# A change to a kernel

A Trainium2 kernel in Tile for eight cores. Each change is traced through the code before it is run; then its result is given, and at the end why.

## The inputs

From the reference program:

~~~python
kernel_name = 'mk_flamingo_gated_d1_seqx_r8_f94d82'
~~~

The reference program's inputs, by name, type and shape, before any split over the cores:

~~~text
x: bfloat16 [64, 128, 128]
ctx_1024: bfloat16 [64, 77, 128]
g_xattn: bfloat16 [1]
g_ffn: bfloat16 [1]
L0_xattn_Wk: bfloat16 [128, 128]
L0_xattn_Wq: bfloat16 [128, 128]
L0_xattn_Wv: bfloat16 [128, 128]
L0_ffn_sim_matrix: bfloat16 [128, 16]
L0_ffn_gates: bfloat16 [16]
L0_ffn_q_proj: bfloat16 [16, 128, 128]
L0_ffn_k_proj: bfloat16 [16, 128, 128]
L0_ffn_v_proj: bfloat16 [16, 128, 128]
L0_ffn_o_proj: bfloat16 [16, 128, 128]
~~~

## The kernel

This version passes the check below. Lines that stand in the diff are not repeated here, as marked.

~~~python
import concourse.bass as bass
from concourse import mybir
from contextlib import ExitStack
from concourse.masks import make_identity
from concourse.libnrt import PhysicalAddress, logical_to_physical_core_id
from concourse.replica_groups import get_dma_mask_from_physical
BF = mybir.dt.bfloat16
F32 = mybir.dt.float32
ALU = mybir.AluOpType
ACTF = mybir.ActivationFunctionType
# ... lines 11 to 26 stand in the diff
def kernel(tc, ins, outs):
# ... lines 28 to 33 stand in the diff
        keep = es.enter_context(tc.sbuf_pool(name="keep", bufs=1))
        dr = es.enter_context(tc.tile_pool(name="dram", bufs=1, space=bass.MemoryType.DRAM))
        psm = es.enter_context(tc.psum_pool(name="psm", bufs=5))
# ... lines 37 to 204 stand in the diff
            n = len(bs)
            b0 = bs[0]
            R = range(n)
            psS = small([128, n, CTX], F32, f"psS{p}")
            for i in R:
# ... lines 210 to 322 stand in the diff
            n = len(GROUPS[p])
# ... lines 324 to 341 stand in the diff
            d = state[p]
            n = len(GROUPS[p])
            R = range(n)
            qk = d["qk"]
            psS = small([128, n, 128], F32, f"psS2{p}")
            for i in R:
# ... lines 348 to 393 stand in the diff
            bs = GROUPS[p]
            for arm in tc.SwitchCoreId([ET.Pool, ET.SP], n=128):
                rank = arm.logical % 8
                home = arm.logical - rank
                if rank == 0:
                    if not entry:
                        cc.wait_entry_barrier(synchronizes=[r[:] for r in recv])
                    tot = 0
                    for r in range(1, 8):
# ... lines 403 to 410 stand in the diff
                    dst = PhysicalAddress.from_phys(logical_to_physical_core_id(home, arm.node_id_4), node_id=arm.node_id_4)
                    m = get_dma_mask_from_physical(arm.pa.phys, dst.phys)
                    cc.remote_dma(recv[p][:, rank, :], ob[:].rearrange("t i c -> t (i c)"), remote_sem=cc.sems[p],
                                  pid=dst.pnc, routing_id=dst.rid, dma_engine_mask=m)
            entry.append(p)
        def run(main, *rest):
            for _ in main:
                for g_ in rest:
                    next(g_, None)
        def chain(*gs):
            for g_ in gs:
                for _ in g_:
                    yield
        def drain(*gs):
# ... lines 425 to 437 stand in the diff
        run(chain(qkv(3), oproj(1)), attn(2), F[4], F[4])
        drain(F[4])
        send(0)
        send(1)
        run(chain(qkv(4), oproj(2)), attn(3))
        send(2)
        A4 = attn(4)
        run(oproj(3), A4, A4)
        drain(A4)
        send(3)
        drain(oproj(4))
        send(4)
~~~

## The check

Each version is built for the chip and then run in the instruction-level simulator with its race detector on. The run must end, and the outputs must be finite and agree with the reference within bounds. A version can fail by a data race, a semaphore race, a deadlock, NaN or inf, wrong values, a read of memory that it has not written, or a refusal by the build. The simulator fills memory that was never written with NaN and refuses most reads of bytes that still belong to an earlier tile. Tile gives a tile its slot at its first write; tiles of one tag take their slots in the order in which the code first writes them, while other ready work may be reordered; a deadlock over slots is found when the kernel is built.

## Change 1, to the kernel above

~~~diff
--- before.py
+++ after.py
@@ -11,16 +11,16 @@
 AX = mybir.AxisListType
 ET = mybir.EngineType
 NB = 8
-T = 128
 C = 128
 E = 16
+EP = 8
 CTX = 77
 EPS = 1e-5
 LN2 = 0.6931471805599453
 RS = 1.0 / (128.0 ** 0.5)
 GROUPS = [[0], [1, 2], [3, 4], [5, 6], [7]]
 NG = len(GROUPS)
-WAITS = 8
+VIA_PE = (0, 1)
 def input_shard_spec():
     ax = ("core_a", "core_b", "hbm")
     return {"x": (ax, None, None), "ctx_1024": (ax, None, None)}
@@ -28,6 +28,7 @@
     nc = tc.nc
     out = outs[0]
     x, ctx = ins["x"], ins["ctx_1024"]
+    V_, A_, P_ = nc.vector, nc.scalar, nc.gpsimd
     with ExitStack() as es:
         cp = es.enter_context(tc.sbuf_pool(name="const", bufs=1))
         sb = es.enter_context(tc.sbuf_pool(name="work", bufs=3))
@@ -37,168 +38,99 @@
         pbg = es.enter_context(tc.psum_pool(name="pbg", bufs=1))
         def small(shape, dt, name):
             return psm.tile(shape, dt, name=name, tag="sm")
-        nc.scalar.preload_act_table_set("natural_log_exp_and_others")
-        ident = cp.tile([128, 128], BF, name="ident")
-        make_identity(nc, ident[:])
-        onesf = cp.tile([128, 128], F32, name="onesf")
-        nc.vector.memset(onesf[:], 1.0)
-        lb = cp.tile([128, 1], F32, name="lb")
-        nc.vector.memset(lb[:], 20.0 * LN2)
-        lb12 = cp.tile([128, 1], F32, name="lb12")
-        nc.vector.memset(lb12[:], 12.0 * LN2)
-        xs0 = cp.tile([128, 1, C], BF, name="xs0")
-        xs1 = cp.tile([128, NB - 1, C], BF, name="xs1")
-        cx = cp.tile([CTX, NB, C], BF, name="cx")
-        wq = cp.tile([128, 128], BF, name="wq")
-        wk = cp.tile([128, 128], BF, name="wk")
-        wv = cp.tile([128, 128], BF, name="wv")
-        sim = cp.tile([128, E], BF, name="sim")
-        gts = cp.tile([128, E], BF, name="gts")
-        gx = cp.tile([128, 1], BF, name="gx")
-        gf = cp.tile([128, 1], BF, name="gf")
-        wts = {n: [cp.tile([128, E // 2, 128], BF, name=f"W{n}{i}") for i in range(2)] for n in "qkvo"}
+        def const(shape, dt, name):
+            return cp.tile(shape, dt, name=name)
+        recv = [keep.tile([128, 8, len(gr) * C], BF, name=f"recv{p}") for p, gr in enumerate(GROUPS)]
+        cc = es.enter_context(tc.collective(replica_groups=[list(range(8))], shared_outs=[r[:] for r in recv], sems=NG))
+        xs0 = const([128, 1, C], BF, "xs0")
+        xs1 = const([128, NB - 1, C], BF, "xs1")
+        cx0 = const([CTX, 1, C], BF, "cx0")
+        cx1 = const([CTX, NB - 1, C], BF, "cx1")
+        wq = const([128, 128], BF, "wq")
+        wk = const([128, 128], BF, "wk")
+        wv = const([128, 128], BF, "wv")
+        sim = const([64, 2, E], BF, "sim")
+        gts = const([128, E], BF, "gts")
+        gx = const([128, 1], BF, "gx")
+        gf = const([128, 1], BF, "gf")
+        wts = {n: [const([128, EP // 2, 2, 128], BF, f"W{n}{i}") for i in range(2)] for n in "qkvo"}
         def xs(b):
             return xs0[:, 0, :] if b == 0 else xs1[:, b - 1, :]
-        xr = x.rearrange("b t c -> t b c")
-        nc.sync.dma_start(out=xs0[:], in_=xr[:, 0:1, :])
-        nc.scalar.dma_start(out=wk[:], in_=ins["L0_xattn_Wk"][:, :])
-        nc.sync.dma_start(out=cx[:], in_=ctx.rearrange("b p c -> p b c"))
-        nc.scalar.dma_start(out=wq[:], in_=ins["L0_xattn_Wq"][:, :])
-        nc.sync.dma_start(out=wv[:], in_=ins["L0_xattn_Wv"][:, :])
-        nc.gpsimd.dma_start(out=gx[:], in_=ins["g_xattn"][:].partition_broadcast(128))
-        nc.gpsimd.dma_start(out=sim[:], in_=ins["L0_ffn_sim_matrix"][:, :])
-        nc.gpsimd.dma_start(out=gts[:], in_=ins["L0_ffn_gates"][:].partition_broadcast(128))
-        nc.gpsimd.dma_start(out=gf[:], in_=ins["g_ffn"][:].partition_broadcast(128))
-        nc.sync.dma_start(out=xs1[:], in_=xr[:, 1:NB, :])
-        for i in range(2):
-            for n_ in "qkv":
-                nc.sync.dma_start(out=wts[n_][i][:], in_=ins[f"L0_ffn_{n_}_proj"][i * 8:i * 8 + 8, :, :].rearrange("e c h -> c e h"))
-        for i in range(2):
-            nc.sync.dma_start(out=wts["o"][i][:], in_=ins["L0_ffn_o_proj"][i * 8:i * 8 + 8, :, :].rearrange("e c h -> c e h"))
-        def wt(n_, e):
-            return wts[n_][e // 8][:, e % 8, :]
-        Sel = cp.tile([128, 4, 128], BF, name="Sel")
-        nc.gpsimd.memset(Sel[:], 0.0)
-        for g_ in range(4):
-            s_ = Sel[32 * g_:32 * g_ + 32]
-            nc.gpsimd.affine_select(out=s_, in_=s_, compare_op=ALU.not_equal, fill=1.0, base=-4 * g_,
-                                    pattern=[[-1, 4], [0, 128]], channel_multiplier=1)
-        recv = [keep.tile([128, 8, len(gr) * C], BF, name=f"recv{p}") for p, gr in enumerate(GROUPS)]
-        cc = es.enter_context(tc.collective(replica_groups=[list(range(8))], shared_outs=[r[:] for r in recv], sems=NG))
-        mv1 = cp.tile([128, NB, 2], F32, name="mv1")
-        rs1 = cp.tile([128, NB], F32, name="rs1")
+        def cx(b):
+            return cx0[:, 0, :] if b == 0 else cx1[:, b - 1, :]
+        def wt(n_, ep, j):
+            return wts[n_][ep // 4][:, ep % 4, j, :]
+        ident = const([128, 128], BF, "ident")
+        ones = const([64, 64], F32, "ones")
+        lb = const([128, 1], F32, "lb")
+        lb12 = const([128, 1], F32, "lb12")
+        Sel = const([128, 2, 2, 64], BF, "Sel")
+        mv1 = const([128, NB, 2], F32, "mv1")
+        rs1 = const([128, NB], F32, "rs1")
         xc = [keep.tile([128, C], F32, name=f"xc{b}") for b in range(NB)]
-        def stats1(lo, hi, eng):
+        rq = const([128, 6], F32, "rq")
+        rqm = const([128, 2], F32, "rqm")
+        wqc = const([128, 128], BF, "wqc")
+        AT = const([128, 128], BF, "AT")
+        vm6 = const([128, 6], F32, "vm6")
+        vm = const([128, 2], F32, "vm")
+        wvE = const([128, C + 1], BF, "wvE")
+        sn = const([64, 2, E], BF, "sn")
+        sg = const([128, E], F32, "sg")
+        sq = const([64, 2, E], F32, "sq")
+        rn = const([64, E], F32, "rn")
+        tgx = const([128, 1], F32, "tgx")
+        tgf = const([128, 1], F32, "tgf")
+        xT, cT, G, V = {}, {}, {}, {}
+        def stats1(lo, hi):
             for b in range(lo, hi):
                 st = sb.tile([128, 6], F32, name=f"st1_{b}", tag="st1")
-                nc.vector.bn_stats(out=st[:], in_=xs(b))
-                nc.vector.bn_aggr(out=mv1[:, b, :], in_=st[:])
-                nc.gpsimd.tensor_scalar(out=xc[b][:], in0=xs(b), scalar1=mv1[:, b, 0:1], scalar2=None, op0=ALU.subtract)
+                V_.bn_stats(out=st[:], in_=xs(b))
+                V_.bn_aggr(out=mv1[:, b, :], in_=st[:])
+                P_.tensor_scalar(out=xc[b][:], in0=xs(b), scalar1=mv1[:, b, 0:1], scalar2=None, op0=ALU.subtract)
+        def scale1(lo, hi):
             r = rs1[:, lo:hi]
-            nc.vector.tensor_scalar(out=r, in0=mv1[:, lo:hi, 1], scalar1=EPS, scalar2=128.0, op0=ALU.add, op1=ALU.mult)
-            nc.scalar.activation(out=r, in_=r, func=ACTF.Ln)
-            nc.scalar.activation(out=r, in_=r, func=ACTF.Exp, scale=-0.5)
-        xT = {}
-        def transpose_x(bs, name):
+            V_.tensor_scalar(out=r, in0=mv1[:, lo:hi, 1], scalar1=EPS, scalar2=128.0, op0=ALU.add, op1=ALU.mult)
+            A_.activation(out=r, in_=r, func=ACTF.Ln)
+            A_.activation(out=r, in_=r, func=ACTF.Exp, scale=-0.5)
+        def tr_x(bs, name):
             ps = small([128, len(bs), 128], BF, "psX" + name)
             for i, b in enumerate(bs):
                 nc.tensor.transpose(out=ps[:, i, :], in_=xs(b), identity=ident[:])
-            t_ = cp.tile([128, len(bs), 128], BF, name="xT" + name)
-            nc.scalar.copy(out=t_[:], in_=ps[:])
+            t_ = const([128, len(bs), 128], BF, "xT" + name)
+            A_.copy(out=t_[:], in_=ps[:])
             for i, b in enumerate(bs):
                 xT[b] = t_[:, i, :]
-        cT, G, V = {}, {}, {}
-        def transpose_ctx(bs, name):
+        def tr_ctx(bs, name):
             ps = small([128, len(bs), CTX + 1], BF, "psC" + name)
             for i, b in enumerate(bs):
-                nc.tensor.transpose(out=ps[:, i, 0:CTX], in_=cx[:, b, :], identity=ident[0:CTX, 0:CTX])
-            t_ = cp.tile([128, len(bs), CTX], BF, name="cT" + name)
-            nc.scalar.copy(out=t_[:], in_=ps[:, :, 0:CTX])
+                nc.tensor.transpose(out=ps[:, i, 0:CTX], in_=cx(b), identity=ident[0:CTX, 0:CTX])
+            t_ = const([128, len(bs), CTX], BF, "cT" + name)
+            A_.copy(out=t_[:], in_=ps[:, :, 0:CTX])
             for i, b in enumerate(bs):
                 cT[b] = t_[:, i, :]
             return t_
-        def keys(t_, bs, name):
-            g = cp.tile([128, len(bs), CTX], BF, name="G" + name)
-            for lo in range(0, len(bs), 4):
-                n = min(4, len(bs) - lo)
-                ps = small([128, n, CTX], F32, f"psG{name}{lo}")
-                nc.tensor.matmul(ps[:], lhsT=AT[:], rhs=t_[:, lo:lo + n, :], start=True, stop=True)
-                nc.scalar.copy(out=g[:, lo:lo + n, :], in_=ps[:])
-            for i, b in enumerate(bs):
-                G[b] = g[:, i, :]
+        def keys(t_, bs, lo, hi, name):
+            n = hi - lo
+            g = const([128, n, CTX], BF, "G" + name)
+            ps = small([128, n, CTX], F32, f"psG{name}")
+            nc.tensor.matmul(ps[:], lhsT=AT[:], rhs=t_[:, lo:hi, :], start=True, stop=True)
+            A_.copy(out=g[:], in_=ps[:])
+            for i in range(n):
+                G[bs[lo + i]] = g[:, i, :]
         def values(bs, name):
             ps = small([CTX, len(bs), C + 1], F32, "psV" + name)
             for i, b in enumerate(bs):
                 nc.tensor.matmul(ps[:, i, :], lhsT=cT[b], rhs=wvE[:], start=True, stop=True)
-            v = cp.tile([CTX, len(bs), C + 1], BF, name="V" + name)
-            nc.scalar.mul(out=v[:], in_=ps[:], mul=tgx[0:CTX, 0:1])
+            v = const([CTX, len(bs), C + 1], BF, "V" + name)
+            A_.mul(out=v[:], in_=ps[:], mul=tgx[0:CTX, 0:1])
             for i, b in enumerate(bs):
                 V[b] = v[:, i, :]
-        stats1(0, 1, None)
-        transpose_x([0], "0")
-        rq = cp.tile([128, 6], F32, name="rq")
-        rqm = cp.tile([128, 2], F32, name="rqm")
-        nc.vector.bn_stats(out=rq[:], in_=wq[:])
-        nc.vector.bn_aggr(out=rqm[:], in_=rq[:])
-        wqc = cp.tile([128, 128], BF, name="wqc")
-        nc.vector.tensor_scalar(out=wqc[:], in0=wq[:], scalar1=rqm[:, 0:1], scalar2=None, op0=ALU.subtract)
-        psA = small([128, 128], F32, "psA")
-        nc.tensor.matmul(psA[:], lhsT=wk[:], rhs=wqc[:], start=True, stop=True)
-        AT = cp.tile([128, 128], BF, name="AT")
-        nc.vector.tensor_copy(out=AT[:], in_=psA[:])
-        t0 = transpose_ctx([0], "0")
-        keys(t0, [0], "0")
-        def tanh(src, name):
-            t_ = cp.tile([128, 1], F32, name=name)
-            nc.scalar.activation(out=t_[:], in_=src[:], func=ACTF.Exp, scale=2.0)
-            nc.vector.tensor_scalar(out=t_[:], in0=t_[:], scalar1=1.0, scalar2=None, op0=ALU.add)
-            nc.vector.reciprocal(out=t_[:], in_=t_[:])
-            nc.vector.tensor_scalar(out=t_[:], in0=t_[:], scalar1=-2.0, scalar2=1.0, op0=ALU.mult, op1=ALU.add)
-            return t_
-        tgx = tanh(gx, "tgx")
-        psW = small([128, 128], BF, "psW")
-        nc.tensor.transpose(out=psW[:], in_=wv[:], identity=ident[:])
-        vm6 = cp.tile([128, 6], F32, name="vm6")
-        vm = cp.tile([128, 2], F32, name="vm")
-        nc.vector.bn_stats(out=vm6[:], in_=psW[:])
-        nc.vector.bn_aggr(out=vm[:], in_=vm6[:])
-        wvE = cp.tile([128, C + 1], BF, name="wvE")
-        nc.vector.tensor_scalar(out=wvE[:, 0:C], in0=psW[:], scalar1=vm[:, 0:1], scalar2=None, op0=ALU.subtract)
-        nc.vector.tensor_copy(out=wvE[:, C:C + 1], in_=vm[:, 0:1])
-        values([0], "0")
+        def tanh_tail(t_):
+            V_.tensor_scalar(out=t_[:], in0=t_[:], scalar1=1.0, scalar2=None, op0=ALU.add)
+            V_.reciprocal(out=t_[:], in_=t_[:])
+            V_.tensor_scalar(out=t_[:], in0=t_[:], scalar1=-2.0, scalar2=1.0, op0=ALU.mult, op1=ALU.add)
         state = [dict() for _ in range(NG)]
-        def setup_rest():
-            transpose_x(list(range(1, 5)), "1")
-            t1 = transpose_ctx(list(range(1, NB)), "1")
-            stats1(1, NB, None)
-            yield
-            keys(t1, list(range(1, NB)), "1")
-            yield
-            values([1, 2], "1")
-            transpose_x(list(range(5, NB)), "2")
-            yield
-            values([3, 4], "2")
-            yield
-            values([5, 6], "3")
-            values([7], "4")
-            yield
-        sn = cp.tile([128, E], BF, name="sn")
-        sg = cp.tile([128, E], F32, name="sg")
-        tgf = []
-        def setup_router():
-            sq = cp.tile([128, E], F32, name="sq")
-            nc.vector.tensor_tensor(out=sq[:], in0=sim[:], in1=sim[:], op=ALU.mult)
-            psN = small([128, E], F32, "psN")
-            nc.tensor.matmul(psN[:], lhsT=onesf[:], rhs=sq[:], start=True, stop=True)
-            rn = cp.tile([128, E], F32, name="rn")
-            nc.vector.tensor_scalar(out=rn[:], in0=psN[:], scalar1=1e-24, scalar2=None, op0=ALU.max)
-            nc.scalar.activation(out=rn[:], in_=rn[:], func=ACTF.Ln, scale=2.0 ** 24)
-            nc.scalar.activation(out=rn[:], in_=rn[:], func=ACTF.Exp, scale=-0.5, bias=lb12[:, 0:1])
-            nc.vector.scalar_tensor_tensor(out=sn[:], in0=sim[:], scalar=RS, in1=rn[:], op0=ALU.mult, op1=ALU.mult)
-            nc.scalar.activation(out=sg[:], in_=gts[:], func=ACTF.Exp, scale=-1.0)
-            nc.vector.tensor_scalar(out=sg[:], in0=sg[:], scalar1=1.0, scalar2=None, op0=ALU.add)
-            nc.vector.reciprocal(out=sg[:], in_=sg[:])
-            tgf.append(tanh(gf, "tgf"))
         def front(p):
             d = state[p]
             bs = GROUPS[p]
@@ -210,113 +142,137 @@
                 nc.tensor.matmul(psS[:, i, :], lhsT=xT[bs[i]], rhs=G[bs[i]], start=True, stop=True)
             yield
             nb = sb.tile([128, n], F32, name=f"nb{p}", tag="nb")
-            nc.vector.tensor_reduce(out=nb[:], in_=psS[:], axis=AX.X, op=ALU.max, negate=True)
-            nc.vector.tensor_tensor(out=nb[:], in0=nb[:], in1=rs1[:, b0:b0 + n], op=ALU.mult)
+            V_.tensor_reduce(out=nb[:], in_=psS[:], axis=AX.X, op=ALU.max, negate=True)
+            V_.tensor_tensor(out=nb[:], in0=nb[:], in1=rs1[:, b0:b0 + n], op=ALU.mult)
             yield
             P = sb.tile([128, n, CTX], BF, name=f"P{p}", tag="P")
             al = sb.tile([128, n], F32, name=f"al{p}", tag="al")
             for i in R:
-                nc.scalar.activation(out=P[:, i, :], in_=psS[:, i, :], func=ACTF.Exp, scale=rs1[:, b0 + i:b0 + i + 1], bias=nb[:, i:i + 1], accum_out=al[:, i:i + 1])
+                A_.activation(out=P[:, i, :], in_=psS[:, i, :], func=ACTF.Exp, scale=rs1[:, b0 + i:b0 + i + 1], bias=nb[:, i:i + 1], accum_out=al[:, i:i + 1])
             yield
             psP = small([CTX, n, 128], BF, f"psP{p}")
             for i in R:
                 nc.tensor.transpose(out=psP[:, i, :], in_=P[:, i, :], identity=ident[:])
-            nc.vector.reciprocal(out=al[:], in_=al[:])
+            V_.reciprocal(out=al[:], in_=al[:])
             yield
             PT = sb.tile([CTX, n, 128], BF, name=f"PT{p}", tag="PT")
-            nc.scalar.copy(out=PT[:], in_=psP[:])
+            A_.copy(out=PT[:], in_=psP[:])
             yield
             psAt = small([128, n, C + 1], F32, f"psAt{p}")
             for i in R:
                 nc.tensor.matmul(psAt[:, i, :], lhsT=PT[:, i, :], rhs=V[bs[i]], start=True, stop=True)
             yield
             x1c = keep.tile([128, n, C], BF, name=f"x1c{p}")
-            m1 = sb.tile([128, n], F32, name=f"m1_{p}", tag="m1_")
-            for i in R:
-                nc.vector.scalar_tensor_tensor(out=x1c[:, i, :], in0=psAt[:, i, 0:C], scalar=al[:, i:i + 1], in1=xc[bs[i]][:], op0=ALU.mult, op1=ALU.add)
-            yield
-            nc.vector.tensor_tensor(out=m1[:], in0=psAt[:, :, C], in1=al[:], op=ALU.mult)
-            nc.vector.tensor_tensor(out=m1[:], in0=m1[:], in1=mv1[:, b0:b0 + n, 0], op=ALU.add)
-            psH = small([128, n, 128], BF, f"psH{p}")
-            for i in R:
-                nc.tensor.transpose(out=psH[:, i, :], in_=x1c[:, i, :], identity=ident[:])
+            for i in R:
+                V_.scalar_tensor_tensor(out=x1c[:, i, :], in0=psAt[:, i, 0:C], scalar=al[:, i:i + 1], in1=xc[bs[i]][:], op0=ALU.mult, op1=ALU.add)
+            yield
+            psH = small([128, 2, n, 128], BF, f"psH{p}")
+            for i in R:
+                for j in range(2):
+                    for s in range(2):
+                        nc.tensor.transpose(out=psH[64 * s:64 * s + 64, j, i, :], in_=x1c[:, i, :].rearrange("t (r j) -> t j r", j=2)[:, j, :], identity=ident[:], tile_position=(0, 64 * s))
             ssq = sb.tile([128, n], F32, name=f"ssq{p}", tag="ssq")
             junk = sb.tile([128, n, C], BF, name=f"junk{p}", tag="junk")
             for i in R:
-                nc.scalar.activation(out=junk[:, i, :], in_=x1c[:, i, :], func=ACTF.Square, accum_out=ssq[:, i:i + 1])
-            yield
-            hT = sb.tile([128, n, 128], BF, name=f"hT{p}", tag="hT")
-            nc.vector.tensor_copy(out=hT[:], in_=psH[:])
-            yield
-            r2 = sb.tile([128, 2, n], F32, name=f"r2{p}", tag=f"r2{p}")
-            nc.vector.tensor_scalar(out=r2[:, 0, :], in0=ssq[:], scalar1=1.0 / C, scalar2=EPS, op0=ALU.mult, op1=ALU.add)
-            nc.vector.tensor_scalar(out=r2[:, 1, :], in0=ssq[:], scalar1=1.0 / C, scalar2=1e-24 / 128.0 * EPS, op0=ALU.mult, op1=ALU.max)
+                A_.activation(out=junk[:, i, :], in_=x1c[:, i, :], func=ACTF.Square, accum_out=ssq[:, i:i + 1])
+            yield
+            hT = sb.tile([128, 2, n, 128], BF, name=f"hT{p}", tag="hT")
+            V_.tensor_copy(out=hT[:], in_=psH[:])
+            yield
+            r2 = keep.tile([128, 2, n], F32, name=f"r2{p}")
+            V_.tensor_scalar(out=r2[:, 1, :], in0=ssq[:], scalar1=1.0 / C, scalar2=1e-24 / 128.0 * EPS, op0=ALU.mult, op1=ALU.max)
+            V_.tensor_scalar(out=r2[:, 0, :], in0=ssq[:], scalar1=1.0 / C, scalar2=EPS, op0=ALU.mult, op1=ALU.add)
             psL = small([128, n, E], F32, f"psL{p}")
             for i in R:
-                nc.tensor.matmul(psL[:, i, :], lhsT=hT[:, i, :], rhs=sn[:], start=True, stop=True)
-            nc.scalar.activation(out=r2[:], in_=r2[:], func=ACTF.Ln, scale=2.0 ** 40)
-            nc.scalar.activation(out=r2[:], in_=r2[:], func=ACTF.Exp, scale=-0.5, bias=lb[:, 0:1])
+                for j in range(2):
+                    nc.tensor.matmul(psL[:, i, :], lhsT=hT[0:64, j, i, :], rhs=sn[:, j, :], start=j == 0, stop=j == 1)
+            A_.activation(out=r2[:], in_=r2[:], func=ACTF.Ln, scale=2.0 ** 40)
+            A_.activation(out=r2[:], in_=r2[:], func=ACTF.Exp, scale=-0.5, bias=lb[:, 0:1])
             yield
             L = sb.tile([128, n, E], F32, name=f"L{p}", tag="L")
             m8 = sb.tile([128, n, 8], F32, name=f"m8{p}", tag="m8")
             for i in R:
-                nc.vector.scalar_tensor_tensor(out=L[:, i, :], in0=psL[:, i, :], scalar=r2[:, 1, i:i + 1], in1=sg[:], op0=ALU.mult, op1=ALU.subtract)
-            for i in R:
-                nc.vector.max(out=m8[:, i, :], in_=L[:, i, :])
+                V_.scalar_tensor_tensor(out=L[:, i, :], in0=psL[:, i, :], scalar=r2[:, 1, i:i + 1], in1=sg[:], op0=ALU.mult, op1=ALU.subtract)
+            for i in R:
+                V_.max(out=m8[:, i, :], in_=L[:, i, :])
             yield
             mp = sb.tile([128, n], F32, name=f"mp{p}", tag="mp")
-            nc.vector.tensor_scalar(out=mp[:], in0=m8[:, :, 0], scalar1=0.0, scalar2=None, op0=ALU.max)
+            V_.tensor_scalar(out=mp[:], in0=m8[:, :, 0], scalar1=0.0, scalar2=None, op0=ALU.max)
+            ex = sb.tile([128, n, E], F32, name=f"ex{p}", tag="ex")
+            for i in R:
+                V_.tensor_scalar(out=ex[:, i, :], in0=L[:, i, :], scalar1=0.0, scalar2=mp[:, i:i + 1], op0=ALU.max, op1=ALU.subtract)
+            A_.activation(out=ex[:], in_=ex[:], func=ACTF.Exp)
+            c4 = sb.tile([128, n], F32, name=f"c4{p}", tag="c4")
+            V_.tensor_scalar(out=c4[:], in0=m8[:, :, 0], scalar1=0.0, scalar2=4.0, op0=ALU.is_gt, op1=ALU.mult)
             thr = sb.tile([128, n], F32, name=f"th{p}", tag="th")
-            nc.vector.scalar_tensor_tensor(out=thr[:], in0=m8[:, :, 0], scalar=0.0, in1=m8[:, :, 1], op0=ALU.is_gt, op1=ALU.add)
-            ex = sb.tile([128, n, E], F32, name=f"ex{p}", tag="ex")
-            nc.vector.scalar_tensor_tensor(out=ex[:], in0=L[:], scalar=0.0, in1=mp[:].unsqueeze(2).to_broadcast([128, n, E]), op0=ALU.max, op1=ALU.subtract)
-            nc.scalar.activation(out=ex[:], in_=ex[:], func=ACTF.Exp)
-            mk = sb.tile([128, n, E], F32, name=f"mk{p}", tag="mk")
-            nc.vector.tensor_tensor(out=mk[:], in0=L[:], in1=thr[:].unsqueeze(2).to_broadcast([128, n, E]), op=ALU.is_ge)
-            nc.vector.scalar_tensor_tensor(out=mk[:], in0=L[:], scalar=0.0, in1=mk[:], op0=ALU.is_gt, op1=ALU.max)
-            yield
-            nc.vector.tensor_tensor(out=ex[:], in0=ex[:], in1=mk[:], op=ALU.mult)
+            for i in R:
+                V_.tensor_scalar(out=thr[:, i:i + 1], in0=c4[:, i:i + 1], scalar1=m8[:, i, 1:2], scalar2=1e-37, op0=ALU.add, op1=ALU.min)
+            m1 = keep.tile([128, n], F32, name=f"m1_{p}")
+            for i in R:
+                V_.scalar_tensor_tensor(out=m1[:, i:i + 1], in0=psAt[:, i, C:C + 1], scalar=al[:, i:i + 1], in1=mv1[:, b0 + i, 0:1], op0=ALU.mult, op1=ALU.add)
+            yield
             sw = sb.tile([128, n], F32, name=f"sw{p}", tag="sw")
-            nc.vector.tensor_reduce(out=sw[:], in_=ex[:], axis=AX.X, op=ALU.add)
-            nc.vector.reciprocal(out=sw[:], in_=sw[:])
-            nc.vector.tensor_tensor(out=sw[:], in0=sw[:], in1=r2[:, 0, :], op=ALU.mult)
-            yield
-            W = keep.tile([128, n, E, 128], BF, name=f"W{p}")
-            k = 8 if p == 0 else n
-            wr = sb.tile([128, k, E], BF, name=f"wr{p}", tag=f"wr{min(p, 1)}")
-            nc.vector.tensor_tensor(out=wr[:], in0=ex[:].to_broadcast([128, k, E]), in1=sw[:].unsqueeze(2).to_broadcast([128, k, E]), op=ALU.mult)
-            psT = small([k * E, 128], BF, f"psT{p}")
-            nc.tensor.transpose(out=psT[:], in_=wr[:], identity=ident[:])
-            yield
-            wT = sb.tile([k * E, 128], BF, name=f"wT{p}", tag=f"wT{min(p, 1)}")
-            nc.vector.tensor_copy(out=wT[:], in_=psT[:])
-            yield
-            Z = sb.tile([128, n, E, 128], BF, name=f"Z{p}", tag="Z")
-            x1r = keep.tile([128, n, C], F32, name=f"x1r{p}")
-            d.update(W=W, r2=r2, Z=Z, x1r=x1r)
-            if p == 0:
-                pw = [small([128, 4, 128], F32, f"psB{g_}") for g_ in range(4)]
-                for i in range(4):
+            for i in R:
+                V_.scalar_tensor_tensor(out=ex[:, i, :], in0=L[:, i, :], scalar=thr[:, i:i + 1], in1=ex[:, i, :], op0=ALU.is_ge, op1=ALU.mult, accum_out=sw[:, i:i + 1])
+            V_.reciprocal(out=sw[:], in_=sw[:])
+            yield
+            if p in VIA_PE:
+                wr = sb.tile([128, n, 8, 2, EP], BF, name=f"wr{p}", tag=f"wr{p}")
+            else:
+                wr = sb.tile([128, 2, EP, n], BF, name=f"wr{p}", tag="wr")
+            for i in R:
+                src = ex[:, i, :].rearrange("t (ep s) -> t s ep", s=2)
+                dst = wr[:, :, :, i]
+                if p in VIA_PE:
+                    dst = wr[:, i]
+                    src = src.unsqueeze(1).to_broadcast([128, 8, 2, EP])
+                V_.tensor_scalar(out=dst, in0=src, scalar1=sw[:, i:i + 1], scalar2=r2[:, 0, i:i + 1], op0=ALU.mult, op1=ALU.mult)
+            W = keep.tile([128, EP, n, 128], BF, name=f"W{p}")
+            Z = sb.tile([128, EP, 2, n, 128], BF, name=f"Z{p}", tag="Z")
+            d.update(W=W, r2=r2, Z=Z)
+            def zmul(e0, e1):
+                k = e1 - e0
+                V_.tensor_tensor(out=Z[:, e0:e1].rearrange("q e j b t -> q e j (b t)"),
+                                     in0=W[:, e0:e1].rearrange("q e b t -> q e (b t)").unsqueeze(2).to_broadcast([128, k, 2, n * 128]),
+                                     in1=hT[:].rearrange("q j b t -> q j (b t)").unsqueeze(1).to_broadcast([128, k, 2, n * 128]), op=ALU.mult)
+            if p in VIA_PE:
+                psT = small([128, n, 128], BF, f"psT{p}")
+                for i in R:
+                    nc.tensor.transpose(out=psT[:, i, :], in_=wr[:, i].rearrange("t d s ep -> t (d s ep)"), identity=ident[:])
+                yield
+                wT = sb.tile([128, n, 128], BF, name=f"wT{p}", tag="wTp")
+                V_.tensor_copy(out=wT[:], in_=psT[:])
+                yield
+                pw = [small([128, 2, n, 128], F32, f"psB{p}_{g_}") for g_ in range(4)]
+                for i in range(2):
                     for g_ in range(4):
                         r_ = slice(32 * g_, 32 * g_ + 32)
-                        nc.tensor.matmul(pw[g_][:, i, :], lhsT=Sel[r_, i, :], rhs=wT[r_, :], start=True, stop=True, tile_position=(32 * g_, 0))
+                        nc.tensor.matmul(pw[g_][:, i], lhsT=Sel[r_, i], rhs=wT[r_], start=True, stop=True, tile_position=(32 * g_, 0))
                 yield
                 for g_ in range(4):
-                    nc.scalar.copy(out=W[:, 0, 4 * g_:4 * g_ + 4, :], in_=pw[g_][:])
-                    nc.vector.tensor_tensor(out=Z[:, 0, 4 * g_:4 * g_ + 4, :], in0=W[:, 0, 4 * g_:4 * g_ + 4, :], in1=hT[:, 0, :].unsqueeze(1).to_broadcast([128, 4, 128]), op=ALU.mult)
+                    A_.copy(out=W[:, 2 * g_:2 * g_ + 2], in_=pw[g_][:])
+                    zmul(2 * g_, 2 * g_ + 2)
+                    yield
             else:
+                psT = small([n * E, 128], BF, f"psT{p}")
+                nc.tensor.transpose(out=psT[:], in_=wr[:].rearrange("t s ep b -> t (s ep b)"), identity=ident[:])
+                yield
+                wT = sb.tile([n * E, 128], BF, name=f"wT{p}", tag="wTd")
+                V_.tensor_copy(out=wT[:], in_=psT[:])
                 wd = dr.tile([n * E, 128], BF, name=f"wd{p}")
                 nc.sync.dma_start(out=wd[:], in_=wT[:])
-                nc.sync.dma_start(out=W[:], in_=wd[:].rearrange("(b e) t -> b e t", b=n).partition_broadcast(128))
-                for _ in range(WAITS):
-                    yield
-                for q in range(2):
-                    for i in R:
-                        es_ = slice(q * 8, q * 8 + 8)
-                        nc.vector.tensor_tensor(out=Z[:, i, es_, :], in0=W[:, i, es_, :], in1=hT[:, i, :].unsqueeze(1).to_broadcast([128, 8, 128]), op=ALU.mult)
-                        yield
-            for i in R:
-                nc.gpsimd.tensor_scalar(out=x1r[:, i, :], in0=x1c[:, i, :], scalar1=m1[:, i:i + 1], scalar2=None, op0=ALU.add)
+                for s in range(2):
+                    nc.sync.dma_start(out=W[64 * s:64 * s + 64].rearrange("q e b t -> q (e b t)"),
+                                      in_=wd[8 * n * s:8 * n * (s + 1), :].rearrange("r t -> (r t)").partition_broadcast(64))
+                for _ in range(6):
+                    yield
+                for q in range(0, EP, 2):
+                    zmul(q, q + 2)
+                    yield
+            x1r = keep.tile([128, n, C], F32, name=f"x1r{p}")
+            for i in R:
+                P_.tensor_scalar(out=x1r[:, i, :], in0=x1c[:, i, :], scalar1=m1[:, i:i + 1], scalar2=None, op0=ALU.add)
+            d.update(x1r=x1r)
             yield
         def qkv(p):
             d = state[p]
@@ -324,18 +280,19 @@
             Z = d["Z"]
             psQK = pbg.tile([128, 2, n, 128], F32, name=f"psQK{p}", tag="qk")
             psV = pbg.tile([128, n, 128], F32, name=f"psVV{p}", tag="v")
-            for e in range(E):
-                f, l = e == 0, e == E - 1
-                nc.tensor.matmul(psQK[:, 0], lhsT=wt("q", e), rhs=Z[:, :, e, :], start=f, stop=l, skip_group_check=True)
-                nc.tensor.matmul(psQK[:, 1], lhsT=wt("k", e), rhs=Z[:, :, e, :], start=False, stop=l, skip_group_check=True)
-                for i in range(n):
-                    nc.tensor.matmul(psV[:, i, :], lhsT=Z[:, i, e, :], rhs=wt("v", e), start=f and i == 0, stop=l, skip_group_check=True)
-                if e % 2 == 1 and not l:
+            for ep in range(EP):
+                for j in range(2):
+                    f, l = ep + j == 0, ep == EP - 1 and j == 1
+                    nc.tensor.matmul(psQK[:, 0], lhsT=wt("q", ep, j), rhs=Z[:, ep, j], start=f, stop=l, skip_group_check=True)
+                    nc.tensor.matmul(psQK[:, 1], lhsT=wt("k", ep, j), rhs=Z[:, ep, j], start=False, stop=l, skip_group_check=True)
+                    for i in range(n):
+                        nc.tensor.matmul(psV[:, i, :], lhsT=Z[:, ep, j, i, :], rhs=wt("v", ep, j), start=f and i == 0, stop=l, skip_group_check=True)
+                if ep < EP - 1:
                     yield
             qk = sb.tile([128, 2, n, 128], BF, name=f"qk{p}", tag="qk")
             v = sb.tile([128, n, 128], BF, name=f"v{p}", tag="vv")
-            nc.scalar.copy(out=qk[:], in_=psQK[:])
-            nc.scalar.copy(out=v[:], in_=psV[:])
+            A_.copy(out=qk[:], in_=psQK[:])
+            V_.tensor_copy(out=v[:], in_=psV[:])
             d.update(qk=qk, v=v)
             yield
         def attn(p):
@@ -348,46 +305,55 @@
                 nc.tensor.matmul(psS[:, i, :], lhsT=qk[:, 0, i, :], rhs=qk[:, 1, i, :], start=True, stop=True)
             yield
             mx = sb.tile([128, n], F32, name=f"mx2{p}", tag="mx2")
-            nc.vector.tensor_reduce(out=mx[:], in_=psS[:], axis=AX.X, op=ALU.max, negate=True)
-            nc.vector.tensor_scalar(out=mx[:], in0=mx[:], scalar1=RS, scalar2=None, op0=ALU.mult)
+            V_.tensor_reduce(out=mx[:], in_=psS[:], axis=AX.X, op=ALU.max, negate=True)
+            V_.tensor_scalar(out=mx[:], in0=mx[:], scalar1=RS, scalar2=None, op0=ALU.mult)
             P = sb.tile([128, n, 128], BF, name=f"P2{p}", tag="P2")
             al2 = sb.tile([128, n], F32, name=f"al2{p}", tag="al2")
             for i in R:
-                nc.scalar.activation(out=P[:, i, :], in_=psS[:, i, :], func=ACTF.Exp, scale=RS, bias=mx[:, i:i + 1], accum_out=al2[:, i:i + 1])
+                A_.activation(out=P[:, i, :], in_=psS[:, i, :], func=ACTF.Exp, scale=RS, bias=mx[:, i:i + 1], accum_out=al2[:, i:i + 1])
             yield
             psP = small([128, n, 128], BF, f"psP2{p}")
             for i in R:
                 nc.tensor.transpose(out=psP[:, i, :], in_=P[:, i, :], identity=ident[:])
             PT = sb.tile([128, n, 128], BF, name=f"PT2{p}", tag="PT2")
-            nc.scalar.copy(out=PT[:], in_=psP[:])
-            yield
-            psO = small([128, n, 128], F32, f"psO{p}")
-            for i in R:
-                nc.tensor.matmul(psO[:, i, :], lhsT=d["v"][:, i, :], rhs=PT[:, i, :], start=True, stop=True)
-            oT = sb.tile([128, n, 128], BF, name=f"oT{p}", tag="oT")
-            nc.scalar.copy(out=oT[:], in_=psO[:])
-            nc.vector.tensor_tensor(out=al2[:], in0=al2[:], in1=d["r2"][:, 0, :], op=ALU.mult)
-            nc.vector.reciprocal(out=al2[:], in_=al2[:])
-            nc.vector.tensor_scalar(out=al2[:], in0=al2[:], scalar1=tgf[0][:, 0:1], scalar2=None, op0=ALU.mult)
-            yield
-            Z2 = sb.tile([128, n, E, 128], BF, name=f"Z2{p}", tag="Z2")
-            for i in R:
-                for q in range(2):
-                    es_ = slice(q * 8, q * 8 + 8)
-                    nc.vector.tensor_tensor(out=Z2[:, i, es_, :], in0=d["W"][:, i, es_, :], in1=oT[:, i, :].unsqueeze(1).to_broadcast([128, 8, 128]), op=ALU.mult)
-                yield
+            A_.copy(out=PT[:], in_=psP[:])
+            yield
+            psO = small([128, 2, n, 128], F32, f"psO{p}")
+            for i in R:
+                for j in range(2):
+                    for s in range(2):
+                        nc.tensor.matmul(psO[64 * s:64 * s + 64, j, i, :], lhsT=d["v"][:, i, :].rearrange("t (r j) -> t j r", j=2)[:, j, :], rhs=PT[:, i, :], start=True, stop=True, tile_position=(0, 64 * s))
+            oT = sb.tile([128, 2, n, 128], BF, name=f"oT{p}", tag="oT")
+            A_.copy(out=oT[:], in_=psO[:])
+            V_.tensor_tensor(out=al2[:], in0=al2[:], in1=d["r2"][:, 0, :], op=ALU.mult)
+            V_.reciprocal(out=al2[:], in_=al2[:])
+            V_.tensor_scalar(out=al2[:], in0=al2[:], scalar1=tgf[:, 0:1], scalar2=None, op0=ALU.mult)
+            yield
+            Z2 = sb.tile([128, EP, 2, n, 128], BF, name=f"Z2{p}", tag="Z2")
             d.update(Z2=Z2, al2=al2)
+            W = d["W"]
+            for e0 in range(0, EP, 2):
+                V_.tensor_tensor(out=Z2[:, e0:e0 + 2].rearrange("q e j b t -> q e j (b t)"),
+                                 in0=W[:, e0:e0 + 2].rearrange("q e b t -> q e (b t)").unsqueeze(2).to_broadcast([128, 2, 2, n * 128]),
+                                 in1=oT[:].rearrange("q j b t -> q j (b t)").unsqueeze(1).to_broadcast([128, 2, 2, n * 128]), op=ALU.mult)
+                if e0 == EP // 2 - 2:
+                    yield
+            yield
         def oproj(p):
             d = state[p]
             n = len(GROUPS[p])
             ob = keep.tile([128, n, C], BF, name=f"ob{p}")
             ps = pbg.tile([128, n, 128], F32, name=f"psOo{p}", tag="o")
+            for ep in range(EP):
+                for j in range(2):
+                    for i in range(n):
+                        nc.tensor.matmul(ps[:, i, :], lhsT=d["Z2"][:, ep, j, i, :], rhs=wt("o", ep, j), start=ep + j + i == 0, stop=ep == EP - 1 and j == 1, skip_group_check=True)
+                if ep % 4 == 3:
+                    yield
             for i in range(n):
-                for e in range(E):
-                    nc.tensor.matmul(ps[:, i, :], lhsT=d["Z2"][:, i, e, :], rhs=wt("o", e), start=e == 0, stop=e == E - 1, skip_group_check=True)
-                nc.vector.scalar_tensor_tensor(out=ob[:, i, :], in0=ps[:, i, :], scalar=d["al2"][:, i:i + 1], in1=d["x1r"][:, i, :], op0=ALU.mult, op1=ALU.add)
-                yield
+                V_.scalar_tensor_tensor(out=ob[:, i, :], in0=ps[:, i, :], scalar=d["al2"][:, i:i + 1], in1=d["x1r"][:, i, :], op0=ALU.mult, op1=ALU.add)
             d.update(ob=ob)
+            yield
         entry = []
         def send(p):
             ob = state[p]["ob"]
@@ -403,8 +369,8 @@
                         m = get_dma_mask_from_physical(
                             logical_to_physical_core_id(home + r, arm.node_id_4), arm.pa.phys)
                         tot += bin(m).count("1")
+                    nc.sync.dma_start(out=out[bs[0]:bs[0] + len(bs), :, :].rearrange("b t c -> t b c"), in_=ob[:])
                     cc.wait_inc(cc.sems[p], tot, acquire=[recv[p][:]])
-                    nc.sync.dma_start(out=out[bs[0]:bs[0] + len(bs), :, :].rearrange("b t c -> t b c"), in_=ob[:])
                     for i, b in enumerate(bs):
                         nc.sync.dma_start(out=out.rearrange("(r b) t c -> b t r c", r=8)[b, :, 1:8, :], in_=recv[p][:, 1:8, i * C:(i + 1) * C])
                 else:
@@ -425,13 +391,139 @@
             for g_ in gs:
                 for _ in g_:
                     pass
-        setup_router()
         F = [front(p) for p in range(NG)]
-        run(F[0], chain(SR := setup_rest(), F[1]))
-        drain(SR)
-        run(qkv(0), F[1], F[1], F[2])
-        drain(F[1])
-        run(qkv(1), attn(0), F[2], F[2], F[3])
+        f0 = lambda: next(F[0], None)
+        f1 = lambda: next(F[1], None)
+        B1 = list(range(1, NB))
+        with tc.manual_schedule(engines={ET.PE, ET.DVE, ET.Activation, ET.Pool, ET.SP}):
+            xr = x.rearrange("b t c -> t b c")
+            cr = ctx.rearrange("b p c -> p b c")
+            nc.sync.dma_start(out=wq[:], in_=ins["L0_xattn_Wq"][:, :])
+            A_.dma_start(out=wk[:], in_=ins["L0_xattn_Wk"][:, :])
+            A_.preload_act_table_set("natural_log_exp_and_others")
+            make_identity(nc, ident[:])
+            P_.dma_start(out=gx[:], in_=ins["g_xattn"][:].partition_broadcast(128))
+            P_.dma_start(out=sim[:], in_=ins["L0_ffn_sim_matrix"].rearrange("(r j) e -> r j e", j=2))
+            P_.dma_start(out=gts[:], in_=ins["L0_ffn_gates"][:].partition_broadcast(128))
+            P_.dma_start(out=gf[:], in_=ins["g_ffn"][:].partition_broadcast(128))
+            nc.sync.dma_start(out=cx0[:], in_=cr[:, 0:1, :])
+            nc.sync.dma_start(out=xs0[:], in_=xr[:, 0:1, :])
+            nc.sync.dma_start(out=wv[:], in_=ins["L0_xattn_Wv"][:, :])
+            nc.sync.dma_start(out=cx1[:], in_=cr[:, 1:NB, :])
+            nc.sync.dma_start(out=xs1[:], in_=xr[:, 1:NB, :])
+            for grp in ((0, "qkv"), (1, "qkv"), (0, "o"), (1, "o")):
+                for n_ in grp[1]:
+                    src = ins[f"L0_ffn_{n_}_proj"].rearrange("e c h -> (e c h)").rearrange("(ep q f) -> q ep f", ep=EP, f=256)
+                    nc.sync.dma_start(out=wts[n_][grp[0]][:].rearrange("q e j h -> q e (j h)"), in_=src[:, grp[0] * 4:grp[0] * 4 + 4, :])
+            V_.memset(ones[:], 1.0)
+            V_.memset(lb[:], 20.0 * LN2)
+            V_.memset(lb12[:], 12.0 * LN2)
+            V_.bn_stats(out=rq[:], in_=wq[:])
+            V_.bn_aggr(out=rqm[:], in_=rq[:])
+            V_.tensor_scalar(out=wqc[:], in0=wq[:], scalar1=rqm[:, 0:1], scalar2=None, op0=ALU.subtract)
+            psA = small([128, 128], F32, "psA")
+            nc.tensor.matmul(psA[:], lhsT=wk[:], rhs=wqc[:], start=True, stop=True)
+            t0 = tr_ctx([0], "0")
+            tr_x([0], "0")
+            V_.tensor_copy(out=AT[:], in_=psA[:])
+            stats1(0, 1)
+            scale1(0, 1)
+            keys(t0, [0], 0, 1, "0")
+            f0()
+            A_.activation(out=tgx[:], in_=gx[:], func=ACTF.Exp, scale=2.0)
+            psW = small([128, 128], BF, "psW")
+            nc.tensor.transpose(out=psW[:], in_=wv[:], identity=ident[:])
+            V_.bn_stats(out=vm6[:], in_=psW[:])
+            V_.bn_aggr(out=vm[:], in_=vm6[:])
+            f0()
+            f0()
+            V_.tensor_scalar(out=wvE[:, 0:C], in0=psW[:], scalar1=vm[:, 0:1], scalar2=None, op0=ALU.subtract)
+            V_.tensor_copy(out=wvE[:, C:C + 1], in_=vm[:, 0:1])
+            tanh_tail(tgx)
+            t1 = tr_ctx(B1, "1")
+            values([0], "0")
+            f0()
+            V_.tensor_tensor(out=sq[:], in0=sim[:], in1=sim[:], op=ALU.mult)
+            stats1(1, 3)
+            f0()
+            f0()
+            tr_x([1, 2], "1")
+            keys(t1, B1, 0, 2, "1")
+            f0()
+            scale1(1, 3)
+            psN = small([64, E], F32, "psN")
+            for j in range(2):
+                nc.tensor.matmul(psN[:], lhsT=ones[:], rhs=sq[:, j, :], start=j == 0, stop=j == 1)
+            V_.tensor_scalar(out=rn[:], in0=psN[:], scalar1=1e-24, scalar2=None, op0=ALU.max)
+            A_.activation(out=rn[:], in_=rn[:], func=ACTF.Ln, scale=2.0 ** 24)
+            A_.activation(out=rn[:], in_=rn[:], func=ACTF.Exp, scale=-0.5, bias=lb12[0:64, 0:1])
+            f0()
+            f0()
+            V_.scalar_tensor_tensor(out=sn[:], in0=sim[:], scalar=RS, in1=rn[:].unsqueeze(1).to_broadcast([64, 2, E]), op0=ALU.mult, op1=ALU.mult)
+            A_.activation(out=sg[:], in_=gts[:], func=ACTF.Exp, scale=-1.0)
+            V_.tensor_scalar(out=sg[:], in0=sg[:], scalar1=1.0, scalar2=None, op0=ALU.add)
+            V_.reciprocal(out=sg[:], in_=sg[:])
+            f0()
+            f1()
+            values([1, 2], "1")
+            P_.memset(Sel[:], 0.0)
+            for g_ in range(4):
+                s_ = Sel[32 * g_:32 * g_ + 32]
+                P_.affine_select(out=s_, in_=s_, compare_op=ALU.not_equal, fill=1.0, base=-2 * g_,
+                                 pattern=[[-1, 2], [-8, 2], [0, 64]], channel_multiplier=1)
+            f0()
+            f1()
+            f0()
+            f1()
+            f0()
+            f0()
+            f1()
+            f0()
+            f1()
+            f0()
+            f1()
+            f0()
+            f1()
+            f0()
+            f0()
+            f0()
+            q0 = qkv(0)
+            next(q0)
+            f1()
+            f1()
+            next(q0)
+            f1()
+            f1()
+            next(q0)
+            f1()
+            f1()
+            next(q0)
+            f1()
+            f1()
+            f1()
+            next(q0)
+            f1()
+            f1()
+            next(q0)
+            f1()
+            f1()
+            f0()
+            next(q0)
+            drain(q0)
+            drain(F[1])
+            drain(F[0])
+            stats1(3, NB)
+            scale1(3, NB)
+            A_.activation(out=tgf[:], in_=gf[:], func=ACTF.Exp, scale=2.0)
+            tanh_tail(tgf)
+        tr_x([3, 4, 5, 6], "2")
+        keys(t1, B1, 2, 4, "2")
+        values([3, 4], "2")
+        keys(t1, B1, 4, 7, "3")
+        tr_x([7], "3")
+        values([5, 6], "3")
+        values([7], "4")
+        run(qkv(1), attn(0), F[2], F[2], F[2], F[3])
         drain(F[2])
         run(chain(qkv(2), oproj(0)), attn(1), F[3], F[3], F[4])
         drain(F[3])
~~~

### Trace

**Step 1. Hunks in order.**
- Constants: `EP = 8`, `VIA_PE = (0, 1)`; T and WAITS go.
- Setup: const tiles declared up front, the collective entered earlier. `wts` becomes `[128, 4, 2, 128]`, `sim`/`sn` become `[64, 2, E]`, `Sel` becomes `[128, 2, 2, 64]`, cx is split.
- front: `hT`, `Z`, `W` get a pair layout, `m1` moves late, threshold and mask are rewritten, and group 1 now also broadcasts through PE.
- qkv, attn, oproj: loops over ep and j.
- send: own output DMA moves ahead of the wait.
- Schedule: a `manual_schedule` region for setup, F[0], F[1] and qkv(0), then a tail.

**Step 2. Weight layout.** `"(ep q f) -> q ep f", ep=EP, f=256` on 16·128·128 = 262144 elements gives 32768 per ep, which is two experts and q = 128. So q = 64s + r, f = (j, h), and the element is proj[2ep+s, 2r+j, h]. The source slice `grp[0] * 4` to `+ 4` matches `wts[n_][ep // 4][:, ep % 4, j, :]` at ep = 0, 3, 4 and 7.

**Step 3. Does hT match?** `psH[64 * s:64 * s + 64, j, i, :]` receives the transpose of x1c columns 2r+j, so hT[64s+r, j] = x1c[:, 2r+j]. The four (s, j) blocks fill the whole tile before `V_.tensor_copy(out=hT[:], in_=psH[:])`. For n = 2 psH takes 1024 bytes, one bank. The two positions (0,0) and (0,64) are column tiles; the Trainium skill's PSUM page lets column tiles share a bank on disjoint partitions and forbids only row tiles. No accumulation follows, so cleared bits harm nothing.

**Step 4. Router logits.** sn[r, j] comes from sim row 2r+j. The two matmuls with `hT[0:64, j, i, :]` cover all 128 channels, `start=j == 0`. For i = 1 the start clears the bank's bits after i = 0 has finished both j, so nothing is lost. psN sums over 64 rows and both j; `lb12[0:64, 0:1]` matches 64 partitions.

**Step 5. Is the mask still the same?** With m8_0 > 0, c4 = 4, and 4 + m8_1 exceeds 1e-37 because L lies within a few units of zero, so thr = 1e-37 and the mask is L > 0 in effect. With m8_0 ≤ 0, thr = m8_1 exactly, which keeps the top two. That equals the old max of the two masks. The `accum_out=sw` form relies on a sum along the row; its op1 is `mult`, and the printed lines do not say how this builder reduces. The old code summed with ALU.add. This remains an open residue.

**Step 6. Broadcast through PE.** wr row order is (d, s, ep), d = 0..7, 128 rows. Block g holds d = 2g and 2g+1. `base=-2 * g_, pattern=[[-1, 2], [-8, 2], [0, 64]]` sets 1 where p = 2g + i + 8s. At g = 0, i = 0: p = 0 and 8. At g = 3, i = 1: p = 7 and 15, below 32. That row is (s, ep = 2g+i), so pw[g][64s.., i] is the weight of expert 2(2g+i)+s, and `W[:, 2 * g_:2 * g_ + 2]` puts it at ep = 2g+i. Each pw is at most 2·2·128·4 = 2048 bytes, one bank. The four row tiles write four separate tiles, so no bank is shared between row tiles.

**Step 7. DMA broadcast, p ≥ 2.** wT rows are (s, ep, b), 8n per s. `wd[8 * n * s:8 * n * (s + 1), :]` flattened is (ep, b, t), the order of `W[64 * s:64 * s + 64]`. For n = 1 the cut is at row 8 of 16. Both halves are written before zmul; the tiles carry the dependency.

**Step 8. Can the five "sm" slots deadlock in program order?** psAt is now read by m1 after psL has been read. Front stages: 6 psAt, 8 psH, 10 psL, 12 m1, 14 psT, 16 four psB.
- First tiles: psA, psC0, psX0, psG0, psS0, psW, psC1, psV0, psP0, psAt0, psX1, psG1, psN, psH0, psL0.
- psL0 is the fifth tile after psAt0. Under strict rotation it would wait for psAt0, whose last read stands behind L; but allocation is from a free pool, and psX1, psG1, psN are already read by then. It takes one of those.
- f0 number 12 releases psAt0 with psS1 and psV1 around, three or four live at most.
- f0 number 16: psT0 was read in 15 and psP1 by f1 number 5, so four slots go to psB0 and the fifth to psAt1 at f1 number 6. Exactly five, and 17 to 20 read the psB0 tiles without needing a new one.
- f1 number 8 psH1 comes after those reads. f1 number 12 frees psAt1 before the psB1 tiles of number 16.

**Step 9. Tail slots.** In `run(qkv(1), attn(0), F[2], F[2], F[2], F[3])` trip 4 writes psO, psL2, psP3 while psAt2 lives until F[2] stage 12 of that trip: four live. The next run frees psAt3 in trip 2 with psS2_1 and psS4 about. F[4] reaches stage 11 there and m1 first in the following run. No cycle. The sb tags hT, Z, al (three slots) have their fourth user after the first is consumed.

**Step 10. Names before reads.** f0 number 6 needs V[0]: `values([0], "0")` precedes number 4, wvE and tgx earlier still. Number 10 needs sn, number 11 sg; both are emitted before. Sel precedes number 16. F[1] needs xT, G of 1 and 2 (`tr_x([1, 2], "1")`, `keys(t1, B1, 0, 2, "1")`), `values([1, 2], "1")` before its stage 6, rs1 from `scale1(1, 3)`. F[2] on uses `stats1(3, NB)` and the tail keys; B1[2:4] = 3, 4 and B1[4:7] = 5, 6, 7. tgf precedes attn.

**Step 11. Accumulation groups.** psV starts once at ep = j = i = 0, and the other i overwrites on clear bits. psQK half 1 never starts but half 0's start clears the bank first. oproj interleaves i with one start, `start=ep + j + i == 0`. The old per-i start would have broken here; the new one does not.

**Step 12. attn and send.** psO takes 2·2·128·4 = 2048 bytes; single matmuls in column tiles, all written before oT. W carries r2, and al2 divides it out as before. Z2's two halves are both traced before oproj(p), since attn has 6 yields against 8 or more trips, or a drain. Own-rank output covers out[bs], the received ones r = 1..7: disjoint, so the DMA ahead of `wait_inc` needs nothing from it.

**Step 13. Operands.** zmul patterns have three free dims; wr's `[128, 8, 2, EP]` also three. Pool touches no PSUM. m1 takes one PSUM tensor input. All pairs of SBUF inputs of the `V_` operations start at partition 0.

**Step 14. Weighing.** No certain fault was found. The riskiest access is the late read of psAt in m1, closed by f1 number 12 standing before the psB1 tiles and psX1's read freeing a slot for psL0. The residues are the `accum_out` reduction and `tile_position` on a transpose. The forecast is a pass.

Verdict before the run: it passes the check (chance of passing: 77 in 100).

### Result

The version passed the check.

## Why change 1 passed

A near version deadlocked:

~~~text
concourse.bass_interp.DeadlockException: Deadlock detected!
Tile psB1_3_479 (needed by I-483, InstMatmult from kernel.py::247) is waiting for a slot of tag 'sm' of pool 'psm' (bufs=5); all of that tag's slots are held by psAt0_266, psAt1_380, psB1_0_476, psB1_1_477, psB1_2_478.
If the tiles on a line above must be live at the same time, raise bufs= for their tag or give some of them another tag.
Core 0, ins I-484, InstMatmult from kernel.py::247 deadlocked waiting for instruction I-483, InstMatmult from kernel.py::247 to start in instruction I-484
[cut]
~~~

From that version to this one:

~~~diff
--- before.py
+++ after.py
@@ -208,4 +208,7 @@
             for i in R:
                 V_.tensor_scalar(out=thr[:, i:i + 1], in0=c4[:, i:i + 1], scalar1=m8[:, i, 1:2], scalar2=1e-37, op0=ALU.add, op1=ALU.min)
+            m1 = keep.tile([128, n], F32, name=f"m1_{p}")
+            for i in R:
+                V_.scalar_tensor_tensor(out=m1[:, i:i + 1], in0=psAt[:, i, C:C + 1], scalar=al[:, i:i + 1], in1=mv1[:, b0 + i, 0:1], op0=ALU.mult, op1=ALU.add)
             yield
             sw = sb.tile([128, n], F32, name=f"sw{p}", tag="sw")
@@ -268,7 +271,5 @@
                     yield
             x1r = keep.tile([128, n, C], F32, name=f"x1r{p}")
-            m1 = sb.tile([128, n], F32, name=f"m1_{p}", tag="m1_")
-            for i in R:
-                V_.scalar_tensor_tensor(out=m1[:, i:i + 1], in0=psAt[:, i, C:C + 1], scalar=al[:, i:i + 1], in1=mv1[:, b0 + i, 0:1], op0=ALU.mult, op1=ALU.add)
+            for i in R:
                 P_.tensor_scalar(out=x1r[:, i, :], in0=x1c[:, i, :], scalar1=m1[:, i:i + 1], scalar2=None, op0=ALU.add)
             d.update(x1r=x1r)
~~~

The place that could most easily break is the five-slot tag "sm" while group 0 and group 1 each ask for four `psB` tiles. `psAt` stays held until its last reader, the `m1` multiply-add on `psAt[:, i, C:C + 1]`. In this version that line stands just after `thr`, in the stage before `sw`, so `psAt0` is released before `pw = [small([128, 2, n, 128], F32, f"psB{p}_{g_}") for g_ in range(4)]` is reached, and `psAt1` likewise before group 1's four.

The near version kept the same line beside `x1r`, behind the copies out of `pw`. Its message lists the holders: `psAt0`, `psAt1`, `psB1_0`, `psB1_1`, `psB1_2`, with `psB1_3` waiting. In the schedule group 0's last stage is the `f0()` that follows `f1` number 20, so `psAt0`'s last reader was emitted after group 1's matmuls of `f1` number 16, and `psAt1`'s after the copies that need all four tiles. PE stops at `psB1_3`, the matmul behind it waits too, and under the fixed order neither reader comes earlier. The deciding rule, that a slot is freed only after its tile's last access, is shown by the message; `bufs=5` is in the code.

The moved `m1` also goes from `work` to `keep`, so it no longer holds one of the three slots of tag `m1_` until the Pool add.

On a chip. No chip run of this version is shown, and a pass in the simulator leaves that open.

The trace in hindsight. The forecast was right. Step 8 decided it: it asked what holds `psAt`, and placed `m1` in stage 12, before the `psB` tiles of stage 16; step 14 named the same access as the riskiest.

Step 8 is also right in "psL0 is the fifth tile after psAt0": the schedule writes `psX1`, `psG1` and `psN`, then `psH0` in f0 number 8 and `psL0` in number 10. Its "allocation is from a free pool" is what lets `psL0` pass the live `psAt0`.

The pass settles, in the simulator, both residues of step 14: the `accum_out` sum and the transpose with `tile_position`.

To carry over. When a change makes one stage take several tiles of a tag at once, count the older tiles of that tag whose last reader is emitted after that stage, under a fixed instruction order across all interleaved groups.
